# A change to a kernel

A Trainium2 kernel in raw Bass for eight cores. Each change is traced through the code before it is run; then its result is given, and at the end why.

## The inputs

From the reference program:

~~~python
kernel_name = 'mk_decoder_postln_d1_seqx_r4_c0ace6'
~~~

The reference program's inputs, by name, type and shape, before any split over the cores:

~~~text
x: float32 [4, 512, 256]
ctx_512: float32 [4, 1024, 128]
L0_attn_Wq: float32 [256, 1024]
L0_attn_Wk: float32 [256, 1024]
L0_attn_Wv: float32 [256, 1024]
L0_attn_Wo: float32 [1024, 256]
L0_attn_bo: float32 [256]
L0_xattn_Wk: float32 [256, 256]
L0_xattn_bk: float32 [256]
L0_xattn_Wq: float32 [256, 256]
L0_xattn_bq: float32 [256]
L0_xattn_Wv: float32 [256, 256]
L0_xattn_bv: float32 [256]
L0_xattn_Wck: float32 [128, 256]
L0_xattn_bck: float32 [256]
L0_xattn_Wcq: float32 [256, 256]
L0_xattn_bcq: float32 [256]
L0_xattn_Wcv: float32 [128, 256]
L0_xattn_bcv: float32 [256]
L0_xattn_Wp: float32 [256, 256]
L0_xattn_bp: float32 [256]
L0_ffn_w1: float32 [1024, 256]
L0_ffn_conv_w: float32 [1024, 1, 3]
L0_ffn_conv_b: float32 [1024]
L0_ffn_w2: float32 [256, 1024]
~~~

## The kernel

This version passes the check below. Parts that the changes do not touch are left out, as marked.

~~~python
from contextlib import ExitStack
import concourse.bass as bass
import numpy as np
from concourse import mybir
ALU = mybir.AluOpType
ACT = mybir.ActivationFunctionType
AX = mybir.AxisListType
F32 = mybir.dt.float32
F32R = mybir.dt.float32r
BF16 = mybir.dt.bfloat16
F16 = mybir.dt.float16
CORES = 8
P = 128
B, S, D = 4, 512, 256
CTX, CD = 1024, 128
H = 16
TT = S // P
KT = D // P
BANK = 512
HID = 1024
HC = HID // P
EPS = 1e-5
NEG = -1.0e30
ROUND = 12582912.0
DH1 = 64
KL, QH, QL, KH = range(4)
GRP = 4
WIDE_UNITS = [[(0, 0)], [(1, 0), (3, 384)], [(2, 0)]]
WIDE_WIDTHS = [512, 512, 256]
WIDE_ROW_UNITS = [[(3, 0, 0), (2, 1, 0), (0, 1, 384)], [(1, 2, 0)]]
WIDE_U, WIDE_R, WIDE_LAG, WIDE_RING = len(WIDE_UNITS), len(WIDE_ROW_UNITS), 2, 4
WIDE_BY_VECTOR = (0,)
WIDE_MAX_ROW = 96
EARLY = 6
TILE_STEP = P + 4
NQ = TILE_STEP + P
RUN = P + 2
TILE_COLS = [(0, P), (TILE_STEP, NQ)]
LATE = P
MASKED = NQ - LATE
OWN_TILES = [(0, 3), (1, 2)]
DH2 = 16
SCALE1, SCALE2 = DH1 ** -0.5, DH2 ** -0.5
STACK = 3 * DH2
ROWS2 = STACK + 2
V2 = 2 * DH2
BOTH = 2
PAIRS = H // BOTH
QUAD = 4
QUADS = H // QUAD
RING2 = 4
PRING = 10
LAG = 2
UNIT_STEPS = 4
GROUPS = H // GRP
AWAKE = {2: 32, 14: 4, 15: 10}
def owners(units, who):
    count, out = {}, []
    for n in range(units):
        w = who(n)
        count[w] = count.get(w, 0) + 1
        out.append((w, count[w]))
    return out
def wide_blocks(u):
    return [(j, qt, c + (qt - j) * P) for j, c in WIDE_UNITS[u] for qt in range(j, TT)]
class Step:
    def __init__(self, t, near, pair, u):
        self.t, self.near, self.pair, self.u = t, near, pair, u
        self.quad = pair // 2
        self.slot = pair % RING2
        self.set = 2 * self.quad + int(near)
        self.pieces = [(u, 0, NQ, 0), (u + 2, LATE, MASKED, NQ)] if near else [(u, 0, NQ, 0)]
        self.width = sum(w for _, _, w, _ in self.pieces)
CROSS_UNITS, NEAR_UNITS = CTX // P, 2
SINGLE_QUADS = (0, QUADS - 1)
def second_steps():
    steps = []
    for q in range(QUADS):
        pairs = (2 * q, 2 * q + 1)
        if q in SINGLE_QUADS:
            order = [(False, p, u) for p in pairs for u in range(CROSS_UNITS)]
        else:
            order = [(False, p, u) for u in range(CROSS_UNITS) for p in pairs]
        order += [(True, p, u) for u in range(NEAR_UNITS) for p in pairs]
        for near, p, u in order:
            steps.append(Step(len(steps), near, p, u))
    return steps
STEPS = second_steps()
GROUPS2 = []
# ... lines 90 to 93 left out
FIRST = [min(s.t for s in STEPS if s.near == near and s.pair in pairs) for near, pairs in GROUPS2]
GROUP_OF = {(near, p): g for g, (near, pairs) in enumerate(GROUPS2) for p in pairs}
LAST_OF, LAST_IN_SET, FIRST_IN_SET = {}, {}, {}
# ... lines 97 to 100 left out
TICKS = len(STEPS) + LAG
SLOT_ORDER = [(near, p) for near, pairs in GROUPS2 for p in pairs]
TURN_AHEAD = 6
TURN_LAG = 3
REST = 2
LATE_UNITS = [("own", 0), ("own", 1)]
FINISH = {}
def group_units(g):
    near, pairs = GROUPS2[g]
    if near:
        return ([("near_b", g, p, ab) for p in pairs for ab in range(BOTH)] + [("near_a", g, ab) for ab in range(BOTH)]
                + [("halo", g, 0), ("turn", g)])
    return ([("cross", g, p, ab, tile, half) for p in pairs for tile in range(2) for half in range(2) for ab in range(BOTH)]
            + [("halo", g, half) for half in range(2)] + [("turn", g)])
def side_schedule():
    at = {}
    def put(t, unit):
        at.setdefault(t, []).append(unit)
    units = []
    for g in range(len(GROUPS2)):
        turn = FIRST[g] - TURN_AHEAD
        *others, last = group_units(g)
        if g < 2:
            for unit in others + [last] * (g == 0):
                put(-1, unit)
            if g:
                put(turn, last)
            continue
        put(turn, last)
        units += [(unit, turn - TURN_LAG) for unit in others]
    done, owed = 0, 0.0
    for t in range(len(STEPS)):
        last = {deadline: n + 1 for n, (_, deadline) in enumerate(units)}
        owed += max([(n - done) / (deadline - t + 1) for deadline, n in last.items() if n > done], default=0.0)
        while owed > 0.5 and done < len(units):
            put(t, units[done][0])
            done, owed = done + 1, owed - 1
    assert done == len(units)
    quiet = FIRST[-1] - TURN_AHEAD + 1
    for n, unit in enumerate(LATE_UNITS):
# ... lines 141 to 150 left out
SIDE, SIDE_AT = side_schedule()
SIDE_INDEX = {unit: n for n, unit in enumerate(SIDE)}
FIRST_SIDES = SIDE_INDEX["turn", 0]
V_AT = (8, FIRST_SIDES)
SIDE_BANK = [n % 4 if n < FIRST_SIDES else n % 3 for n in range(len(SIDE))]
SIDE_BEFORE = [max((m for m in range(n) if SIDE_BANK[m] == SIDE_BANK[n]), default=None) for n in range(len(SIDE))]
JOINS = [unit for unit in SIDE if unit[0] == "join"]
JOIN_TICK = {unit: t for t in SIDE_AT for unit in SIDE_AT[t] if unit[0] == "join"}
SIDE_TICKS = max(max(SIDE_AT), TICKS + 1) + 1
SIDE_OWN = owners(len(SIDE), lambda n: "act" if SIDE[n][0] == "join" else "dve")
# ... lines 161 to 169 left out
def banks2():
    out, turn = [], 0
    for kind, *what in UNITS2:
        if kind == "cv":
            out.append(4 + what[0])
        else:
            out.append(turn % 4)
            turn += 1
    return out
BANK2 = banks2()
BEFORE2 = [max((m for m in range(n) if BANK2[m] == BANK2[n]), default=None) for n in range(len(UNITS2))]
WIDE_TURNS = {(6, 1): 0, (7, 1): 1, (10, 1): 2, (11, 1): 3, (14, 1): 4, (15, 1): 5}
STAGED = [unit for unit in UNITS2 if unit[0] in ("q", "k", "cq", "ck")]
STAGES = 4
COLS = {"q": 0, "k": 1, "cq": 2, "ck": 3}
def decoder_layer(nc, a, out):
    ctx = ExitStack()
    with ctx:
        def sb(name, shape, dt, scope=ctx):
            return scope.enter_context(nc.sbuf_tensor(name, shape, dt))
        def sem(name):
            return ctx.enter_context(nc.semaphore(name))
# ... lines 192 to 209 left out
        wscale = sb("wscale", [P, 2], F32)
        rows = sb("bias_rows", [P, 2, D], F32)
        cols = sb("bias_cols", [P, 6, KT], F32)
        convw = sb("convw", [P, HC, 3], F32)
        convb = sb("convb", [P, HC], F32)
        xs = sb("xs", [P, TT, D], F32)
        x1 = xs
        xt = sb("xt", [P, KT, S], F32)
        wroom = ExitStack()
        wq = sb("wq", [P, KT, H * DH1], F32, wroom)
        wroom.close()
        cs = sb("cs", [P, CTX // P, CD], F32)
        ct = sb("ct", [P, CTX], F32)
        x2 = sb("x2", [P, 3, D], F32)
        x1_own = x2
        stats = sb("stats", [P, TT, 6], F32)
        mv = sb("mv", [P, TT, 2], F32)
        sd = sb("sd", [P, TT], F32)
        rstd = sb("rstd", [P, TT], F32)
        am = sb("am", [P, 3], F32)
        mc = sb("mc", [P, 3], F32)
        inv = sb("inv", [P, 3], F32)
        d1 = sb("d1", [P, 3], F32)
        d2 = sb("d2", [P, 3], F32)
        wsum = sb("wsum", [P, 2], F32)
        winv = sb("winv", [P, 2], F32)
        mx = sb("mx", [P, GRP, TT], F32)
        halo_q = sb("halo_q", [P, 2 * RING2, P], F32R)
        nmx = sb("nmx", [P, GRP, 2, TT], F32R)
        nm = sb("nm", [2 * TT, GRP, P], F32R)
        rec = sb("rec", [P, 2, TT], F32)
        mx_half = sb("mx_half", [P, 2, 3, 2 * BOTH], F32)
        mx_own = sb("mx_own", [P, 3, 2 * BOTH], F32)
        mx_parts = sb("mx_parts", [P, 3, 2, 2 * BOTH], F32R)
        mx_rows = sb("mx_rows", [3 * 2 * 2 * BOTH, 2, P], F32R)
        arena = ExitStack()
        first_chunks = sb("first_chunks", [P, EARLY, 4, S], F32, arena)
        w2n = sb("w2n", [P, 2, HID], F32, arena)
        w1n = sb("w1n", [P, HC, D], F32, arena)
        del first_chunks
        arena.close()
        arena = ExitStack()
        qk = sb("qk", [P, 8, 4, S], F32R, arena)
        arena.close()
        arena = ExitStack()
        y1t = sb("y1t", [P, 8, S], F32, arena)
        arena.close()
        arena = ExitStack()
        probs = sb("probs", [P, PRING, BOTH, NQ + MASKED], F32, arena)
        wx = {n: sb(n, [P, KT, D], F32, arena) for n in ("wxq", "wxk", "wxv", "wxcq", "wxp")}
        wx["wxck"] = sb("wxck", [P, D], F32, arena)
        wx["wxcv"] = sb("wxcv", [P, D], F32, arena)
        stage = sb("stage", [P, STAGES, 2, S], F32R, arena)
        xo = sb("xo", [P, KT, NQ], F32, arena)
        xh = sb("xh", [P, KT, P], F32, arena)
        arena.close()
        arena = ExitStack()
        ht = sb("ht", [P, HC, 2 * P], F32, arena)
        hq = sb("hq", [P, HC, 2 * P], BF16, arena)
        hpad = sb("hpad", [P, 3, 2, RUN], F32, arena)
        conv = sb("conv", [P, 2, 2 * P], F32, arena)
        habs = sb("habs", [P, 2, 2 * P], F32, arena)
        hmax = sb("hmax", [P, 2 * P], F32, arena)
        xq = sb("xq", [P, 3, D], BF16, arena)
        xqt = sb("xqt", [P, KT, 2 * TILE_STEP], BF16, arena)
        diag = sb("diag", [P, 3, P], F32, arena)
        before_wxp = sb("before_wxp", [P, KT, D], F32, arena)
# ... lines 277 to 328 left out
        ps = ctx.enter_context(nc.psum_tensor("ps", [P, 4, BANK], F32))
        ps_s = ctx.enter_context(nc.psum_tensor("ps_s", [P, 2, BANK], F32))
        ps_o = ctx.enter_context(nc.psum_tensor("ps_o", [P, 2, BANK], F32))
        near_stack = nc.dram_tensor("near_stack", (KT, 3, P, NQ + S), F32).ap()
        cross_stack = nc.dram_tensor("cross_stack", (KT, 3, P, NQ + CTX), F32).ap()
# ... lines 334 to 360 left out
        side_ready, side_read = sem("side_ready"), sem("side_read")
# ... lines 362 to 374 left out
        def upper(t):
            return t.bitcast(BF16).rearrange("p (n two) -> p n two", two=2)[:, :, 1]
        def wide_head(g, i):
            return g * GRP + 2 * (i % 2) + i // 2
        def bank1(n):
            return (ps_s if n % 4 < 2 else ps_o)[:, n % 2, :]
        def bank2(n):
            return ps[:, n % 4, :]
        def out_bank(n, x):
            return ps[:, 1 if n else 2 + x, 0:D]
        def unit_bank(n):
            b = BANK2[n]
            return ps[:, b, :] if b < 4 else first_side_bank(b - 4)
        def first_side_bank(b):
            return ps_s[:, b, :] if b < 2 else ps_o[:, 3 - b, :]
        def v_dst(m):
            t = vc16 if m < 4 else v16
            at = 2 * (m if m < 4 else m - 4)
            return t[:, :, at:at + 2, 0:DH2].rearrange("p h t d -> p t h d")
        def slots_of(near):
            return slots_n if near else slots_c
        def max_row_count(g):
            return 16 * 3 * BOTH * (g // 2 + 1)
        def max_rows_of(g):
            near, pairs = GROUPS2[g]
            return slice(pairs[0] % RING2, pairs[-1] % RING2 + 1), slice(pairs[0] % 2, pairs[-1] % 2 + 1)
        def tiles_of(t):
            return t[:, 0:2 * TILE_STEP].rearrange("p (s n) -> p s n", s=2)[:, :, 0:P]
        def side_bank(n):
            return first_side_bank(SIDE_BANK[n])
        def staged_bank(m):
            return unit_bank(AT2[STAGED[m]])
        def score_bank(s):
            return ps[:, 2 * (s.t % 2):2 * (s.t % 2) + 2, :]
        @block.sync
        def _(eng):
# ... lines 411 to 428 left out
            def load_qk(s, g):
                half, c = slice(64 * (s // 2), 64 * (s // 2) + 64), 2 * g + s % 2
                for to, frm in ((qk1[0:64, s], qk[half, c, QH::2, :]), (qk1[64:128, s], qk[half, c, QL:, :])):
                    eng.dma_start(to.bitcast(F32), frm.bitcast(F32)).then_inc(loaded[s], 16)
            def load_second(s, g):
                half, c = slice(64 * (s // 2), 64 * (s // 2) + 64), 2 * g + s % 2
                eng.dma_start(qk2[0:64, s].bitcast(F32), qk[half, c, KL:QL, :].bitcast(F32))\
                   .then_inc(second_loaded[s], 16)
            def max_row(s):
                to = qk2[WIDE_MAX_ROW:WIDE_MAX_ROW + 2, s, 1, :]
                eng.dma_start(to.bitcast(F32).rearrange("r (a n) -> r a n", a=TT), nm[:, s, :].bitcast(F32))\
                   .then_inc(max_rows[s], 16)
# ... lines 441 to 470 left out
            def stack_out(m):
                which, c, half = STAGED[m]
                s = m % STAGES
                eng.wait_ge(st_lo, m + 1)
                stack = near_stack if which in ("q", "k") else cross_stack
                is_q = which in ("q", "cq")
                first, width = (0, NQ) if is_q else (NQ + half * S, S)
                parts = stack[c, :, :, first:first + width].rearrange("r p n -> p r n")
                high, low = (slice(0, 2), 2) if is_q else (slice(0, 3, 2), 1)
                eng.dma_start(parts[:, high, :], stage[:, s, 0, 0:width].bitcast(F32).unsqueeze(1).broadcast_to([P, 2, width]))\
                   .then_inc(st_out[s], 16)
                eng.dma_start(parts[:, low, :], stage[:, s, 1, 0:width].bitcast(F32)).then_inc(st_out[s], 16)
            def stacks_written(stages):
                for s in range(STAGES):
                    eng.wait_ge(st_out[s], 32 * len([m for m in range(stages) if m % STAGES == s]))
            def load_head(near, p):
                s, width = p % RING2, NQ + (S if near else CTX)
                for ab in range(BOTH):
                    c, first = divmod((BOTH * p + ab) * DH2, P)
                    stack = (near_stack if near else cross_stack)[c, :, first:first + DH2, :]
                    eng.dma_start(slots_of(near)[64 * ab:64 * ab + STACK, s, 0:width].bitcast(F32), stack)\
                       .then_inc(head_loaded[near][s], 16)
# ... lines 493 to 540 left out
        def _(eng):
            def free(owner, n, act, dve):
                if n >= 4:
                    who, count = owner[n - 4]
                    eng.wait_ge(act if who == "act" else dve, count)
            def turn(bank, src, n=4):
                for j in range(n):
                    mm = eng.transpose(bank[:, j * P:(j + 1) * P], src(j), ident[:, :])
                return mm
# ... lines 550 to 562 left out
            def turn_max(n):
                eng.wait_ge(maxed, n + 1)
                if n:
                    eng.wait_ge(max_kept, n)
                if n < 4:
                    eng.wait_ge(i_kept, (4, 4, 6, 8)[n])
                elif n - 4 < 2 * (8 - EARLY):
                    eng.wait_ge(p1_dve, 8 + 2 * EARLY + n - 3)
                elif sum(1 for head, _ in WIDE_TURNS if head + 1 < n):
                    eng.wait_ge(y1t_kept, sum(1 for head, _ in WIDE_TURNS if head + 1 < n))
                eng.transpose(ps[0:2 * TT, 3, 0:P], nmx[:, n % GRP, :, :].bitcast(F32).rearrange("p r t -> p (r t)"),
                              ident[:, :]).then_inc(max_turned, 1)
# ... lines 575 to 591 left out
            def weigh(n, u):
                s = (n * WIDE_U + u) % WIDE_RING
                h = wide_head(n // GRP, n % GRP)
                if u in WIDE_BY_VECTOR:
                    eng.wait_ge(split_v, n * len(WIDE_BY_VECTOR) + WIDE_BY_VECTOR.index(u) + 1)
                else:
                    by_pool = [x for x in range(WIDE_U) if x not in WIDE_BY_VECTOR]
                    eng.wait_ge(split_p, n * len(by_pool) + by_pool.index(u) + 1)
                if u == 0:
                    if n > 1:
# ... lines 602 to 646 left out
            def project(n, bank):
                c, which = divmod(n - 10, 2)
                w = wk if which else wq
                for kt in range(KT):
                    mm = eng.matmul(bank, w[:, kt, c * P:(c + 1) * P], xt[:, kt, :],
                                    start=(kt == 0), stop=(kt == KT - 1))
                mm.then_inc(p1, 1)
# ... lines 654 to 669 left out
            def between(n, u):
                k = 2 * n + u - 1
                if u and k < 4:
                    turn_ffn(4 + k)
                elif u == 1 and 2 <= n < 2 + 2 * (8 - EARLY):
                    eng.wait_ge(max_kept, n + 2)
                    project(N1 + n - 2, ps[:, 3, :])
                elif (n, u) in WIDE_TURNS:
                    c = WIDE_TURNS[n, u]
                    eng.wait_ge(stored, 4 * (c // 2) + 4)
                    eng.wait_ge(max_kept, min(n + 2, H))
                    turn(ps[:, 3, :], lambda t: y1[:, t, c * P:(c + 1) * P]).then_inc(y_turned, 1)
            def score_unit(t):
                n, u = divmod(t, WIDE_U)
                score(n, u)
                if u == 0 and n + 2 < H:
                    row_unit(n + 2, 1)
                between(n, u)
                if u == 2 and n + 3 < H:
                    row_unit(n + 3, 0)
                if u == 2 and n + 2 < H:
                    turn_max(n + 2)
            for t in range(WIDE_LAG):
# ... lines 693 to 697 left out
            def unit2(n):
                kind, *what = UNITS2[n]
                if BEFORE2[n] is not None:
                    who, count = own2[BEFORE2[n]]
                    eng.wait_ge(p2_act if who == "act" else p2_dve, count)
                product2(kind, what, unit_bank(n)).then_inc(p2, 1)
            def product2(kind, what, bank):
                if kind == "ct":
                    if what[0] == 0:
                        eng.wait_ge(row_read, H * WIDE_R)
                        eng.wait_ge(max_kept, H)
                        eng.wait_ge(y1t_kept, len(WIDE_TURNS))
                        eng.wait_ge(c_in, 16)
                    mm = turn(bank, lambda t: cs[:, 4 * what[0] + t, :])
                elif kind == "y":
                    eng.wait_ge(stored, H)
                    mm = turn(bank, lambda t: y1[:, t, what[0] * P:(what[0] + 1) * P])
                elif kind == "out":
                    if what[0] == 0:
# ... lines 717 to 741 left out
                elif kind == "xt":
                    mm = turn(bank, lambda t: x1[:, t, what[0] * P:(what[0] + 1) * P])
                elif kind in ("cq", "k", "q"):
                    emptied(("xt", 1) if kind == "k" else ("xo", 1))
# ... lines 746 to 752 left out
                        for kt in range(KT):
                            mm = eng.matmul(bank[:, t * D:(t + 1) * D], xt[:, kt, at * P:(at + 1) * P],
                                            wx["wxv"][:, kt, :], start=(kt == 0), stop=(kt == KT - 1))
                elif what[0] == 0:
                    for x, (c0, c1) in enumerate(TILE_COLS):
                        for kt in range(KT):
                            mm = eng.transpose(bank[:, x * D + kt * P:x * D + (kt + 1) * P], xo[:, kt, c0:c1], ident[:, :])
                else:
                    eng.wait_ge(halo_spread, KT)
                    for kt in range(KT):
                        mm = eng.transpose(bank[:, kt * P:(kt + 1) * P], xh[:, kt, :], ident[:, :])
                return mm
            def emptied(unit):
                who, count = own2[AT2[unit]]
                eng.wait_ge(p2_act if who == "act" else p2_dve, count)
            for n in range(AT2["v", 4]):
                unit2(n)
            def head_rows(near, p, ab, n):
                return slots_of(near)[64 * ab:64 * ab + n, p % RING2, :]
            def keys(j, n=P):
                return slice(NQ + j * P, NQ + j * P + n)
            def side(n):
                kind, *what = SIDE[n]
                bank = side_bank(n)
                if SIDE_BEFORE[n] is not None:
                    who, count = SIDE_OWN[SIDE_BEFORE[n]]
                    eng.wait_ge(join_kept if who == "act" else side_read, count)
                if SIDE[n] in LATE_UNITS:
                    product2(kind, what, bank).then_inc(side_ready, 1)
                    return
                if kind in ("turn", "join"):
                    if kind == "turn":
                        eng.wait_ge(own_maxed, what[0] + 1)
                        mm = eng.transpose(bank[0:12 * BOTH, 0:P], mx_parts[:].bitcast(F32).rearrange("p t r n -> p (t r n)"),
                                           ident[:, :])
                    else:
                        near, c, half = what
                        which = 2 * (2 * c + half) + int(near)
                        eng.wait_ge(sums_kept, which + 1)
                        mm = eng.matmul(bank[:, 0:NQ], join[:, half, :], sums[:, which, :], start=True, stop=True)
                    mm.then_inc(side_ready, 1)
                    return
                g = what[0]
                near, pairs = GROUPS2[g]
                def head_in(p):
                    eng.wait_ge(head_loaded[near][p % RING2], 16 * BOTH * (p // RING2 + 1))
                def masked(dst, mask, j0):
                    for x in range(dst.shape[1] // P):
                        mm = eng.matmul(dst[:, x * P:(x + 1) * P], mask(j0 + x), identb[:, :], start=False, stop=True,
                                        skip_group_check=True)
                    return mm
                if kind == "cross":
                    p, ab, tile, half = what[1:]
                    c0, c1 = TILE_COLS[tile]
                    head_in(p)
                    head = head_rows(near, p, ab, STACK)
                    mm = eng.matmul(bank, head[:, c0:c1], head[:, keys(half * TT, S)], start=True, stop=True)
                elif kind == "near_b":
                    p, ab = what[1:]
                    c0, c1 = TILE_COLS[1]
                    head_in(p)
                    head = head_rows(near, p, ab, STACK)
                    eng.matmul(bank, head[:, c0:c1], head[:, keys(0, S)], start=True, stop=True)
                    mm = masked(bank[:, 2 * P:4 * P], lambda j: own_mask[:, j, c0 - LATE:c1 - LATE], 2)
                elif kind == "near_a":
                    ab = what[1]
                    c0, c1 = TILE_COLS[0]
                    for x, p in enumerate(pairs):
                        head = head_rows(near, p, ab, STACK)
                        eng.matmul(bank[:, 2 * P * x:2 * P * (x + 1)], head[:, c0:c1], head[:, keys(0, 2 * P)],
                                   start=(x == 0), stop=True, skip_group_check=True)
                    for x in range(BOTH):
                        mm = masked(bank[:, 2 * P * x:2 * P * (x + 1)], lambda j: own_mask[:, j, c0:c1], 0)
                else:
                    half = what[1]
                    eng.wait_ge(halo_set, BOTH * (SLOT_ORDER.index((near, pairs[-1])) + 1))
                    for p in pairs:
                        mm = eng.matmul(bank, halo_q[:, RING2 * int(near) + p % RING2, :],
# ... lines 831 to 835 left out
            def sides(t):
                for unit in SIDE_AT.get(t, []):
                    side(SIDE_INDEX[unit])
            def own_score(s):
# ... lines 840 to 844 left out
                bank = score_bank(s)
                heads = [head_rows(s.near, s.pair, ab, ROWS2) for ab in range(BOTH)]
                for j, q0, w, c in s.pieces:
                    for ab in range(BOTH):
                        mm = eng.matmul(bank[:, ab, c:c + w], heads[ab][:, keys(j)], heads[ab][:, q0:q0 + w],
                                        start=(c == 0), stop=True, skip_group_check=True)
                if s.near:
                    for ab in range(BOTH):
                        for j, q0, w, c in s.pieces:
                            mm = eng.matmul(bank[:, ab, c:c + MASKED], identb[:, :], own_mask[:, j, :], start=False,
                                            stop=True, skip_group_check=True)
                mm.then_inc(own_scored, 1)
            def own_weigh(k):
                steps = STEPS[UNIT_STEPS * k:UNIT_STEPS * (k + 1)]
                eng.wait_ge(own_exped, steps[-1].t + 1)
                if steps[0].t == FIRST_IN_SET[steps[0].set] and steps[0].set > 0:
                    eng.wait_ge(sums_kept, steps[0].set)
                order = [(s, x, ab) for s in steps for x in range(len(s.pieces)) for ab in range(BOTH)]
                if steps[0].quad not in SINGLE_QUADS or steps[0].near:
                    order.sort(key=lambda one: (one[0].u, one[1]))
                for s, x, ab in order:
                    j, q0, w, c = s.pieces[x]
                    strip = 2 * (s.pair % 2) + ab
                    v = (v16 if s.near else vc16)[:, BOTH * s.pair + ab, j, :]
                    first = s.u == 0 and x == 0
                    last = s.u == (NEAR_UNITS if s.near else CROSS_UNITS) - 1 and x == len(s.pieces) - 1
                    mm = eng.matmul(ps_o[V2 * strip:V2 * strip + V2, 0, q0:q0 + w], v,
                                    probs[:, s.t % PRING, ab, c:c + w], start=first, stop=last, skip_group_check=True)
                mm.then_inc(own_summed, 1)
            def keep_awake(n, bank):
                for _ in range(n):
                    eng.matmul(bank, identb[:, :], w1t[:, 0, 0:BANK], start=True, stop=True)
# ... lines 877 to 880 left out
            for n, unit in enumerate(SIDE_AT[-1]):
# ... lines 882 to 885 left out
                side(n)
                if unit[0:2] == ("turn", 0):
                    emptied(("q", 1, 0))
                    emptied(("xt", 1))
# ... lines 890 to 892 left out
            for tick in range(TICKS):
                if tick < len(STEPS):
                    own_score(STEPS[tick])
                sides(tick)
                k, late = divmod(tick - LAG + 1, UNIT_STEPS)
                if late == 0 and k > 0:
                    own_weigh(k - 1)
            for tick in range(TICKS, SIDE_TICKS):
                sides(tick)
            def project(n, c):
                for x in range(2 if n == 0 else 1):
                    lhs = yt_halo[:, c, :] if n else yt[:, c, TILE_COLS[x][0]:TILE_COLS[x][1]]
                    mm = eng.matmul(out_bank(n, x), lhs, wx["wxp"][:, c, :], start=(c == 0), stop=(c == KT - 1))
                return mm
            eng.wait_ge(own_exped, len(STEPS))
            eng.wait_ge(y_done, 2)
            for n in range(2):
# ... lines 910 to 948 left out
            def table_for(func):
                eng.activation(unused[:, :], eps[:, :], func)
            def norm_sd(n, tiles):
                eng.wait_ge(ln_var, n)
                eng.activation(sd[:, 0:tiles], mv[:, 0:tiles, 1], ACT.Sqrt, bias=eps[:, 0:1]).then_inc(ln_sd, 1)
# ... lines 954 to 956 left out
            def v_part(v, at, src, done):
                t, half = divmod(v, 2)
                eng.activation(v64[:, 8 * half:8 * half + 8, t, at:at + 64], src.rearrange("p (h d) -> p h d", d=64),
                               ACT.Copy).then_inc(done, 1)
# ... lines 961 to 967 left out
            def keep_ffn(n):
                eng.wait_ge(i_turned, n + 1)
                src = ps[:, 3, :].bitcast(BF16)[:, 0:BANK]
                if n < 4:
                    dst = w1t[:, n // 2, 512 * (n % 2):512 * (n % 2) + 512]
                else:
                    dst = w2t[:, 2 * (n - 4):2 * (n - 4) + 2, :].rearrange("p c n -> p (c n)")
                eng.activation(dst, src, ACT.Copy).then_inc(i_kept, 1)
            def qk_high(n, bank):
                eng.wait_ge(p1, 11 + n)
                c, which = divmod(n, 2)
                eng.activation(qk[:, c, KH if which else QH, :], bank, ACT.Copy).then_inc(qk_hi, 1)
# ... lines 980 to 1000 left out
            def stage_hi(m):
                which, c, half = STAGED[m]
                w = NQ if which in ("q", "cq") else S
                eng.wait_ge(p2, AT2[STAGED[m]] + 1)
                if m >= STAGES:
                    eng.wait_ge(st_out[m % STAGES], 32 * (m // STAGES))
                eng.activation(stage[:, m % STAGES, 0, 0:w], staged_bank(m)[:, 0:w], ACT.Identity,
                               bias=cols[:, COLS[which], c:c + 1]).then_inc(st_hi, 1)
            def copy2(unit, dst, w):
                n = AT2[unit]
                eng.wait_ge(p2, n + 1)
                eng.activation(dst, unit_bank(n)[:, 0:w], ACT.Copy).then_inc(p2_act, 1)
# ... lines 1013 to 1026 left out
            def keep_sums(which):
                eng.wait_ge(own_summed, LAST_IN_SET[which] // UNIT_STEPS + 1)
                eng.activation(sums[:, which, :], ps_o[:, 0, 0:NQ], ACT.Copy).then_inc(sums_kept, 1)
            def keep_join(n):
                near, c, half = JOINS[n][1:]
                now, others = slice(64 * half, 64 * half + 64), slice(64 - 64 * half, P - 64 * half)
                bank = side_bank(SIDE_INDEX[JOINS[n]])
                eng.wait_ge(side_ready, SIDE_INDEX[JOINS[n]] + 1)
                if c > 0 and half == 0:
                    eng.wait_ge(y_done, 2 * (c - 1) + int(near) + 1)
                eng.activation(rec_own[now, int(near), :], bank[others, 0:NQ], ACT.Copy)
                eng.activation(y_near[now, :] if near else yt[now, c, :], bank[now, 0:NQ], ACT.Copy).then_inc(join_kept, 1)
# ... lines 1039 to 1057 left out
            def natural(dst, src):
                eng.activation(tiles_of(dst), src[:, 0:2 * P].rearrange("p (s n) -> p s n", s=2), ACT.Copy)
                return eng.activation(dst[:, P:P + 4], src[:, 2 * P:3 * P:32], ACT.Copy)
# ... lines 1061 to 1069 left out
            def runs_of(t):
                return t.rearrange("p (s n) -> p s n", s=2)
            def silu(c):
                eng.wait_ge(conved, c + 1)
                eng.activation(ht[:, c, :], conv[:, c % 2, :], ACT.Silu).then_inc(silued, 1)
                eng.wait_ge(silued, c + 1)
                if c > 1:
                    eng.wait_ge(largest_in, c - 1)
                eng.activation(habs[:, c % 2, :], ht[:, c, :], ACT.Abs).then_inc(absed, 1)
# ... lines 1079 to 1091 left out
        def _(eng):
# ... lines 1093 to 1108 left out
            def keep_max(n):
                eng.wait_ge(max_turned, n + 1)
                eng.tensor_copy(nm[:, n % GRP, :], ps[0:2 * TT, 3, 0:P]).then_inc(max_kept, 1)
            def split(n, u):
                t = n * WIDE_U + u
                w, s = WIDE_WIDTHS[u], t % WIDE_RING
                eng.wait_ge(exped, t + 1)
                eng.tensor_tensor(pl_wide[:, s, 0:w], p_wide[:, s, 0:w], upper(p_wide[:, s, 0:w]), ALU.subtract)\
                   .then_inc(split_v, 1)
            def store(n):
                eng.wait_ge(summed, (n + 1) * WIDE_U)
                o = ps_o[:, n % 2, 0:TT * 65].rearrange("p (t c) -> p t c", c=65)
                eng.reciprocal(rec[:, n % 2, :], o[:, :, 64])
                eng.drain()
                h = wide_head(n // GRP, n % GRP)
                eng.tensor_tensor(y1[:, :, h * DH1:(h + 1) * DH1], o[:, :, 0:DH1],
                                  rec[:, n % 2, :].unsqueeze(2).broadcast_to([P, TT, DH1]), ALU.mult)\
                   .then_inc(stored, 1)
            def unit(t):
                n, u = divmod(t, WIDE_U)
                if u in WIDE_BY_VECTOR:
                    split(n, u)
                if u == 1 and 2 <= n < 2 + 2 * (8 - EARLY):
                    qk_low(2 * EARLY + n - 2, ps[:, 3, :])
                if u == 0 and n + 2 < H:
                    row_max(n + 2, 1)
                if u == 2 and n + 3 < H:
                    row_max(n + 3, 0)
                if u == 2 and n + 2 < H:
                    keep_max(n + 2)
            def norm(x, tiles, nth):
# ... lines 1140 to 1148 left out
                for t in range(tiles):
                    op = eng.tensor_scalar(x[:, t, :], x[:, t, :], mv[:, t, 0:1], rstd[:, t:t + 1],
                                           ALU.subtract, ALU.mult)
                return op
            def scales(src, tiles, n, out_scale):
                eng.tensor_scalar(mc[:, 0:tiles], src, 1e-5, 1.0 / 127.0, ALU.max, ALU.mult)
                eng.drain()
                eng.reciprocal(inv[:, 0:tiles], mc[:, 0:tiles])
                eng.tensor_scalar(out_scale[:, 0:tiles], mc[:, 0:tiles], wscale[:, n:n + 1], None, ALU.mult)
                eng.drain()
            for v in range(8):
# ... lines 1160 to 1168 left out
                eng.tensor_tensor(r1[:, v % 2, :].rearrange("p (h d) -> p h d", d=64),
                                  bank1(v + 2).rearrange("p (h d) -> p h d", d=64),
                                  v64[:, 8 * half:8 * half + 8, t, 0:64], ALU.subtract).then_inc(p1_dve, 1)
            eng.wait_ge(i_total, 1)
            eng.tensor_scalar(wscale[:, :], ps[:, 3, 0:2], 1.0 / (HID * D), 1e-5, ALU.mult, ALU.max)
            eng.drain()
            eng.reciprocal(winv[:, :], wscale[:, :])
            eng.drain()
            def quantise(n, step):
                w, q = ((w1n, w1q), (w2n, w2q))[n]
                if step == 0:
                    eng.tensor_scalar(w[:], w[:], winv[:, n:n + 1], ROUND, ALU.mult, ALU.add)
                elif step == 1:
                    eng.tensor_scalar(w[:], w[:], ROUND + 1, ROUND - 1, ALU.min, ALU.max)
                else:
                    eng.tensor_scalar(q[:], w[:], ROUND, None, ALU.subtract).then_inc(i_wq, 1)
                eng.drain()
            def qk_low(n, bank):
                eng.wait_ge(qk_hi, n + 1)
                c, which = divmod(n, 2)
                eng.tensor_tensor(qk[:, c, KL if which else QL, :], bank,
                                  qk[:, c, KH if which else QH, :].bitcast(F32), ALU.subtract).then_inc(p1_dve, 1)
            for n in range(2 * EARLY):
                qk_low(n, bank1(n + 10))
# ... lines 1193 to 1208 left out
            def full(unit):
                n = AT2[unit]
                eng.wait_ge(p2, n + 1)
                return unit_bank(n)
            def stage_lo(m):
                which, c, half = STAGED[m]
                w = NQ if which in ("q", "cq") else S
                eng.wait_ge(st_hi, m + 1)
                eng.scalar_tensor_tensor(out=stage[:, m % STAGES, 1, 0:w], in0=staged_bank(m)[:, 0:w],
                                         scalar=cols[:, COLS[which], c:c + 1],
                                         in1=stage[:, m % STAGES, 0, 0:w].bitcast(F32), op0=ALU.add, op1=ALU.subtract)\
                   .then_inc(p2_dve, 1)
                eng.drain().then_inc(st_lo, 1)
            def v_keep(m):
                unit = ("cv" if m < 4 else "v", m)
                eng.tensor_copy(v_dst(m), full(unit).rearrange("p (t h d) -> p t h d", t=2, d=DH2)).then_inc(p2_dve, 1)
            bank = full(("y", 7))
            eng.tensor_copy(y1t[:, 7, :], bank).then_inc(p2_dve, 1)
            eng.tensor_tensor(cols[:, 4, :], cols[:, 4, :], cols[:, 5, :], ALU.add)
            for m in range(2):
                stage_lo(m)
            eng.wait_ge(x_bo, 1)
            for n in range(2):
                bank = full(("out", n))
                eng.tensor_tensor(x1[:, 2 * n:2 * n + 2, :], bank.rearrange("p (t d) -> p t d", t=2),
                                  xs[:, 2 * n:2 * n + 2, :], ALU.add).then_inc(p2_dve, 1)
            eng.drain()
            norm(x1, TT, 1).then_inc(x1_done, 1)
            for m in (2, 3):
                stage_lo(m)
            for m in range(2):
                v_keep(m)
            stage_lo(4)
            v_keep(2)
            stage_lo(5)
            v_keep(3)
            for m in (6, 7, 8):
                stage_lo(m)
            def finish_maxima(g):
                halves = mx_half[:, 0], mx_half[:, 0 if GROUPS2[g][0] else 1]
                eng.drain()
                eng.tensor_tensor(mx_own[:], *halves, ALU.max)
                eng.tensor_tensor(mx_parts[:, :, 0, :], *halves, ALU.max)
                eng.drain()
                eng.tensor_tensor(mx_parts[:, :, 1, :], mx_own[:], mx_parts[:, :, 0, :].bitcast(F32), ALU.subtract)\
                   .then_inc(own_maxed, 1)
            def side(n):
                kind, *what = SIDE[n]
                bank = side_bank(n)
                if kind == "join":
                    return
                eng.wait_ge(side_ready, n + 1)
                if kind == "cross":
                    g, p, ab, tile, half = what
                    at = 2 * (p % 2) + tile
                    op = eng.tensor_reduce(mx_half[:, half, ab, at:at + 1], bank, AX.X, ALU.max)
                elif kind == "own":
                    t0, t1 = ((0, 2), (2, 3))[what[0]]
                    op = eng.tensor_tensor(x1_own[:, t0:t1, :], bank[:, 0:(t1 - t0) * D].rearrange("p (t d) -> p t d", d=D),
                                           rows[:, 1, :].unsqueeze(1).broadcast_to([P, t1 - t0, D]), ALU.add)
                elif kind == "near_b":
                    g, p, ab = what
                    at = 2 * (p % 2) + 1
                    op = eng.tensor_reduce(mx_half[:, 0, ab, at:at + 1], bank, AX.X, ALU.max)
                elif kind == "near_a":
                    op = eng.tensor_reduce(mx_half[:, 0, what[1], 0::2], bank.rearrange("p (x n) -> p x n", x=BOTH),
                                           AX.X, ALU.max)
                elif kind == "halo":
                    op = eng.tensor_reduce(mx_half[:, what[1], 2, 0:1], bank, AX.X, ALU.max)
                elif kind == "turn":
                    g = what[0]
                    if g > 1:
                        eng.wait_ge(own_max_rows[g % 2], max_row_count(g - 2))
                    op = eng.tensor_copy(mx_rows[:, g % 2, :], bank[0:12 * BOTH, 0:P])
                    op.then_inc(own_max_kept, 1)
                    op = eng.drain()
                op.then_inc(side_read, 1)
                if n + 1 < len(SIDE) and SIDE[n + 1][0] == "turn":
                    finish_maxima(SIDE[n + 1][1])
            def finish(near, c):
                rec = rec_own[:, int(near), :]
                eng.wait_ge(join_kept, JOINS.index(("join", near, c, 1)) + 1)
                eng.reciprocal(rec, rec)
                eng.drain()
                if not near:
                    eng.tensor_tensor(yt[:, c, :], yt[:, c, :], rec, ALU.mult).then_inc(y_done, 1)
                    return
                eng.tensor_tensor(y_near[:], y_near[:], rec, ALU.mult)
                eng.drain()
                eng.scalar_tensor_tensor(out=yt[:, c, :], in0=y_near[:], scalar=cols[:, 4, c:c + 1], in1=yt[:, c, :],
                                         op0=ALU.add, op1=ALU.add)
                eng.drain()
                eng.tensor_copy(yt_halo[:, c, :].rearrange("p (x n) -> p x n", x=4),
                                yt[:, c, P:P + 4].unsqueeze(2).broadcast_to([P, 4, 32])).then_inc(y_done, 1)
            def sides(t):
                for one in SIDE_AT.get(t, []):
                    side(SIDE_INDEX[one])
                for what in FINISH.get(t, []):
                    finish(*what)
            for n, unit in enumerate(SIDE_AT[-1]):
                if n == V_AT[0]:
                    stage_lo(9)
                side(n)
                if unit == ("turn", 0):
                    for m in (4, 5):
                        v_keep(m)
            for tick in range(SIDE_TICKS):
                sides(tick)
            for n, (t0, t1) in ((0, (0, 2)), (1, (2, 3))):
                eng.wait_ge(p3, n + 1)
                src = ps[:, 1:2, 0:D] if n else ps[:, 2:4, 0:D]
                eng.tensor_tensor(x2[:, t0:t1, :], src, x1_own[:, t0:t1, :], ALU.add).then_inc(p3_dve, 1)
            eng.drain()
            norm(x2, 3, 2)
            eng.drain()
            eng.tensor_reduce(am[:, :], x2[:], AX.X, ALU.max, apply_absolute_value=True)
            eng.drain()
            scales(am[:, :], 3, 0, d1)
# ... lines 1327 to 1329 left out
            eng.drain()
            eng.tensor_scalar(tq[:], tq[:], ROUND + 127, ROUND - 128, ALU.min, ALU.max)
            eng.drain()
            eng.tensor_scalar(xq[:], tq[:], ROUND, None, ALU.subtract).then_inc(xq_done, 1)
            def scale(c):
                eng.wait_ge(p3, 6 + c)
                eng.tensor_tensor(hpad[:, c % 3, :, 1:1 + P], tiles_of(bank2(c + 5)), tiles_of(tokscale[:, :]), ALU.mult)
                eng.tensor_tensor(hpad[:, c % 3, :, 0:RUN:RUN - 1],
                                  bank2(c + 5)[:, P:P + 4].rearrange("p (s n) -> p s n", s=2),
                                  tokscale[:, P:P + 4].rearrange("p (s n) -> p s n", s=2), ALU.mult).then_inc(p3_dve, 1)
            def tap(c, n):
                part = conv[:, c % 2, :].rearrange("p (s n) -> p s n", s=2)
                return eng.scalar_tensor_tensor(out=part, in0=hpad[:, c % 3, :, n:n + P], scalar=convw[:, c, n:n + 1],
                                                in1=part, op0=ALU.mult, op1=ALU.add)
            def largest(c):
                eng.wait_ge(absed, c + 1)
                if c:
                    eng.tensor_tensor(hmax[:, :], hmax[:, :], habs[:, c % 2, :], ALU.max).then_inc(largest_in, 1)
                else:
                    eng.tensor_copy(hmax[:, :], habs[:, 0, :]).then_inc(largest_in, 1)
# ... lines 1350 to 1362 left out
            eng.wait_ge(p3, 14)
            eng.tensor_reduce(am[:, 0:2], bank2(13)[:, 0:2 * P].rearrange("p (t n) -> p t n", t=2), AX.X, ALU.max)\
               .then_inc(p3_dve, 1)
            eng.drain()
# ... lines 1367 to 1371 left out
            for part in range(2):
# ... lines 1373 to 1380 left out
                eng.drain()
                eng.tensor_scalar(hq[:, 4 * part:4 * part + 4, :], h, ROUND - 128, ROUND, ALU.max, ALU.subtract)\
                   .then_inc(hq_done, 1)
            eng.wait_ge(p3, 16)
# ... lines 1385 to 1392 left out
        def _(eng):
# ... lines 1394 to 1406 left out
            for v in range(8):
                eng.wait_ge(v_b, v + 1)
                t, half = divmod(v, 2)
                eng.tensor_tensor(v64[:, 8 * half:8 * half + 8, t, 129:193],
                                  r1[:, v % 2, :].rearrange("p (h d) -> p h d", d=64),
                                  v64[:, 8 * half:8 * half + 8, t, 65:129], ALU.subtract).then_inc(v_c, 1)
                if v == 0:
                    eng.memset(v64[:, :, :, 64:65], 1.0)
# ... lines 1415 to 1446 left out
            for near, p in SLOT_ORDER:
                s, g = p % RING2, GROUP_OF[near, p]
                eng.wait_ge(head_loaded[near][s], 16 * BOTH * (p // RING2 + 1))
                if p >= RING2:
                    before = GROUP_OF[near, p - RING2]
                    eng.wait_ge(side_ready, SIDE_INDEX["halo", before, 0 if near else 1] + 1)
                for ab in range(BOTH):
                    eng.drain()
# ... lines 1455 to 1461 left out
SETUP_LOADS = 15
POOL_CHUNKS = 3
SHAPES = {
# ... lines 1465 to 1473 left out
def build_program():
    nc = bass.Bass("TRN2", target_bir_lowering=False)
    aps = {n: nc.dram_tensor(f"in_{n}", shape, F32, kind="ExternalInput").ap() for n, shape in SHAPES.items()}
    out = nc.dram_tensor("out_y", (2 * P, D), F32, kind="ExternalOutput").ap()
    decoder_layer(nc, aps, out)
    return nc
def constants(half):
    first, second = (range(tile * P, (tile + 1) * P) for tile in OWN_TILES[half])
    halo = [first[0] - 1, first[-1] + 1, second[0] - 1, second[-1] + 1]
# ... lines 1483 to 1487 left out
    def masks(key, token):
        return NEG if 0 <= token < key else 0.0
# ... lines 1490 to 1513 left out
    for core in range(CORES):
# ... lines 1515 to 1519 left out
    for core in range(CORES):
# ... lines 1521 to 1525 left out
~~~

## The check

Each version is built for the chip and then run in the instruction-level simulator with its race detector on. The run must end, and the outputs must be finite and agree with the reference within bounds. A version can fail by a data race, a semaphore race, a deadlock, NaN or inf, wrong values, a read of memory that it has not written, or a refusal by the build. The simulator fills memory that was never written with NaN and refuses most reads of bytes that still belong to an earlier tile.

## Change 1, to the kernel above

~~~diff
--- before.py
+++ after.py
@@ -1283,8 +1283,8 @@
                     op.then_inc(own_max_kept, 1)
                     op = eng.drain()
                 op.then_inc(side_read, 1)
-                if n + 1 < len(SIDE) and SIDE[n + 1][0] == "turn":
-                    finish_maxima(SIDE[n + 1][1])
+                if kind == "halo" and what[1] == (0 if GROUPS2[what[0]][0] else 1):
+                    finish_maxima(what[0])
             def finish(near, c):
                 rec = rec_own[:, int(near), :]
                 eng.wait_ge(join_kept, JOINS.index(("join", near, c, 1)) + 1)
~~~

### Trace

1. The diff has one hunk, in the vector engine's `side(n)`. The old rule ran `finish_maxima(g)` after whichever unit sits directly before `("turn", g)` in `SIDE`. The new rule runs it after the group's last halo: `("halo", g, 0)` for near and `("halo", g, 1)` for cross. It touches the time at which `mx_half` is read, `mx_own` and `mx_parts` are written, and `own_maxed` is incremented. No shape, bank or operand changes.

2. Does each group still finish exactly once? `group_units` gives a cross group halos 0 and 1, and a near group only `("halo", g, 0)`. The test selects one per group, and both are last before the turn. `own_maxed` receives one increment per group, in group order, and the tensor engine waits for `own_maxed >= what[0] + 1`. The count holds and the call comes no later than the turn, so no deadlock arises.

3. Is `mx_half` read safely? `finish_maxima` opens with `eng.drain()`, reads `mx_half`, then drains again before the subtract. The next unit's reduce is behind that second drain. The new place also keeps the next group's reduces out of this group's maxima. Closed by those drains.

4. `mx_parts` has one copy: `sb("mx_parts", [P, 3, 2, 2 * BOTH], F32R)`. The tensor engine reads it in `eng.transpose(... mx_parts ...)` of turn g. Vector is protected against that read only by `eng.wait_ge(side_ready, n + 1)` of turn g in its own `side`. The question is whether the last halo of g+1 can precede turn g in `SIDE`. Under the old rule this was impossible to hit, since each finish was tied to its own turn.

5. First groups: tick -1 holds the others of 0, turn 0, then the others of 1. Turn 0 is consumed before halo 1, so that is ordered.

6. Later groups need `GROUPS2`, whose building lines are left out. Printed facts bear on it: `max_rows_of` slices `pairs[0] % 2` to `pairs[-1] % 2 + 1`, which is idle unless some groups hold one pair, and `SINGLE_QUADS = (0, 3)` orders cross steps pair by pair. `near_a` fills two halves, so near groups hold two pairs. The consistent reading is ten groups with FIRST = 0, 8, 16, 20, 36, 40, 56, 60, 68, 76.

7. On that reading the turns from g = 1 are at ticks 2, 10, 14, 30, 34, 50, 54, 62, 70. Cumulative unit counts and deadlines from g = 2 are 7@7, 25@11, 32@27, 50@31, 57@47, 67@51, 77@59, 84@67. Running `owed` by hand: t=0 places 2 (2.083 owed), t=3 reaches 8, so halo 2 follows turn 1 at tick 2. At t=11 done is 25, and halo 3 follows turn 2 at tick 10. By t=17 done is 32, after turn 3 at tick 14. At t=31 done is 50, after turn 4 at tick 30.

8. From t=32 the tightest deadline is 77@59: 27/28 = 0.964. One unit goes in each tick to t=40 (done 59), with owed falling to -0.477. Tick 41 places none (0.471). From t=42 the rate is 18/18 = 1: done is 60 at 42, 66 at 48 and 67 at 49. Unit 67 is `("halo", 7, 1)`, at tick 49, while `("turn", 6)` stands at tick 50.

9. Consequence: vector runs `finish_maxima(6)` at tick 38 and `finish_maxima(7)` at tick 49, both before its wait for turn 6. The tensor engine's turn 6 waits for `own_maxed >= 7`, long satisfied, and for an earlier `side_read` of its bank, with bank reuse three units back. Neither wait covers the second finish, which follows halo 7's `side_read` increment. The vector write of `mx_parts` and the transpose that reads it are then unordered. The Trainium skill's overview calls engines independent processors joined only by semaphores, so this is a real overlap.

10. Would eight groups of two pairs be safe? Halo 6 would fall around ticks 50 and 51 against turn 5 at 50, and the turn is put first in its tick. That reading has no overlap. The tail of `side_schedule` is left out too, so this remains a condition on the finding.

11. Weighing: counts, drains and `mx_half` hold. The one exposed buffer is single-copy `mx_parts`, overwritten for group 7 before turn 6 has read it under the likelier grouping. Wrong maxima mostly cancel in softmax, and the race detector would report first. The forecast is a data race.

Verdict before the run: it fails with a data race (chance of passing: 35 in 100).

### Result

The version failed with a data race.

~~~text
RaceCondition: Single-core race (core 0)
WRITE(mx_parts) without proper synchronization with prior op READ(mx_parts) which is PE instruction #1800, but this WRITE is only synchronized with PE instructions through #1789.
Prior Instruction I-2727 :  PE Matmult out=[dt.float32@ps_s_set+512:[[1024, 24], [1, 128]]] in=[dt.float32@ident_set:[[128, 128], [1, 128]], dt.float32@mx_parts_set:[[24, 128], [1, 24]]] start_tensor_calc=True stop_tensor_calc=True is_transpose=True tile_size=(128, 32) tile_position=(0, 0)  update:S[side_ready]++1
Current Instruction I-4497 : DVE TensorTensor out=[dt.float32r@mx_parts_set:[[24, 128], [8, 3], [1, 4]]] in=[dt.float32@mx_half_set:[[24, 128], [1, 12]], dt.float32@mx_half_set+12:[[24, 128], [1, 12]]] op=AluOpType.max 
~~~

## Trying a fix

Step 4 found the fault; step 9 its likely instance. The racing READ is turn g's transpose, PE #1800 (I-2727); the WRITE, I-4497, is `finish_maxima`'s first `mx_parts` operation, synchronized only through PE #1789. Each finish must follow both its last halo and the preceding turn.

~~~diff
--- before.py
+++ after.py
@@ -1284,6 +1284,9 @@
                     op = eng.drain()
                 op.then_inc(side_read, 1)
-                if kind == "halo" and what[1] == (0 if GROUPS2[what[0]][0] else 1):
-                    finish_maxima(what[0])
+                for group, (is_near, _) in enumerate(GROUPS2):
+                    last_halo = SIDE_INDEX["halo", group, 0 if is_near else 1]
+                    turn_before = SIDE_INDEX["turn", group - 1] if group else -1
+                    if n == max(last_halo, turn_before):
+                        finish_maxima(group)
             def finish(near, c):
                 rec = rec_own[:, int(near), :]
~~~

Vector has waited for turn g's `side_ready` before finish g+1 writes `mx_parts`. Each group still adds one `own_maxed`, before its own turn, so no new wait or deadlock arises and no space is added. A delayed finish could let later reduces overwrite `mx_half`, but never over a longer span than the old rule. A hidden second fault is the remaining risk. Chance of passing: 90 in 100.

The patched version passed the check.

The run confirms that holding each finish until after the previous turn removes the race; the patched version was not run on a chip. The patch cures the fault without a new wait or a second slot. It gives up only the early finish where the last halo precedes the previous turn, since the single `mx_parts` does not allow that overlap.

## Why change 1 failed

A single-copy buffer may be rewritten only after its last reader. Before the change, the test `SIDE[n + 1][0] == "turn"` placed each finish after the vector engine's `side_ready` wait for the previous turn. The change tied the finish to the group's last halo alone, which can stand before the previous turn in `SIDE`. A chip could be harmed (not run): the Trainium skill's architecture overview says engines synchronize only through semaphores, so a turn could read the next group's maxima.

The trace in hindsight. The forecast was right. Step 9 decided it: the second finish precedes the vector engine's wait for the earlier turn. Recounting step 8 gives 59 units done at tick 40, none at 41, 60 at 42 and 67 at 49, so `("halo", 7, 1)` comes one tick before turn 6. Step 6 inferred the ten groups because the lines building `GROUPS2` are left out, and steps 7 to 9 rest on that. The message's second operand, `mx_half_set+12`, is the second half of `mx_half`, which `finish_maxima` reads only for a cross group. So an early finish occurs in a cross group, as step 9 has it and as step 10's reading did not predict, though the message does not print the group number. The remark in step 11 that wrong maxima "mostly cancel in softmax" is untested. The patched version takes the later of the two positions in `SIDE`, so its ordering does not depend on the inferred groups.

To carry over. When a producer's call is moved from just before its consumer to its own last input, walk the interleaved schedule for a trip where it overtakes the previous consumer, and count the buffer's slots against that distance.
